# A change to a kernel

A Trainium2 kernel in Tile. Each change is traced through the code before it is run; then its result is given, and at the end why.

## The inputs

From the reference program:

~~~python
kernel_name = 'mk_adj_preln_d2_adj_512_aa432c'
def setup_inputs(seed: int = 0):
    np.random.seed(seed)
    _w = jnp.asarray
    def _rec_inputs():
        import jax
        import jax.numpy as jnp
        _gk = jax.random.key(seed)
        x = -0.0003929 + 0.9999 * jax.random.normal(jax.random.fold_in(_gk, 1), (32, 512, 512), jnp.float32)
        _w = (1.0 + jnp.arange(512, dtype=jnp.float32)) ** -0.5
        _w = _w / _w.mean()
        _pij = jnp.clip(0.03125 * _w[:, None] * _w[None, :], 0.0, 1.0)
        _a = jax.random.uniform(jax.random.fold_in(_gk, 2), (32, 512, 512)) < _pij
        _a = jnp.logical_or(_a, jnp.eye(512, dtype=bool))
        _af = _a.astype(jnp.float32)
        _af = _af * jax.random.uniform(jax.random.fold_in(_gk, 3), (32, 512, 512), jnp.float32, 0.05, 1)
        adj = _af
        _nm = jnp.ones((32, 512), dtype=bool)
        nodemask = jnp.where(_nm, 1.0, 0.0).astype(jnp.float32)
        return x, adj, nodemask
    x, adj, nodemask = _rec_inputs()
    def _L0_gnn_setup():
        import jax, jax.numpy as jnp
        import numpy as np
        EPS = 1e-06
        key = jax.random.key(seed)
        k1, k2, k3 = jax.random.split(key, 3)
        B, N, F, O = (8, 4096, 512, 512)
        x = jax.random.normal(k1, (B, N, F), dtype=jnp.float32)
        adj = jax.random.uniform(k2, (B, N, N), dtype=jnp.float32)
        W = jax.random.normal(k3, (O, 2 * F), dtype=jnp.float32) * (1.0 / np.sqrt(2 * F))
        return {'x': x, 'adj': adj, 'W': W}
    _L0_gnn_all = _L0_gnn_setup()
    _L0_gnn_in = {k: v for k, v in _L0_gnn_all.items() if k in ('W', )}
    del _L0_gnn_all
    def _L1_gnn_setup():
        import jax, jax.numpy as jnp
        import numpy as np
        B, N, IN_DIM, ATT_DIM = (2, 8192, 512, 512)
        key = jax.random.key(seed)
        k1, k2, k3, k4 = jax.random.split(key, 4)
        X = jax.random.normal(k1, (B, N, IN_DIM), dtype=jnp.float32)
        adj = jax.random.uniform(k2, (B, N, N), dtype=jnp.float32)
        mask = jnp.ones((B, N), dtype=jnp.float32)
        Wqk = jax.random.normal(k3, (IN_DIM, 2 * ATT_DIM), dtype=jnp.float32) / np.sqrt(IN_DIM)
        Wv = jax.random.normal(k4, (IN_DIM, IN_DIM), dtype=jnp.float32) / np.sqrt(IN_DIM)
        return {'X': X, 'adj': adj, 'mask': mask, 'Wqk': Wqk, 'Wv': Wv}
    _L1_gnn_all = _L1_gnn_setup()
    _L1_gnn_in = {k: v for k, v in _L1_gnn_all.items() if k in ('Wqk', 'Wv', )}
    del _L1_gnn_all
    return {
        "x": x,
        "adj": adj,
        "nodemask": nodemask,
        "L0_gnn_W": _L0_gnn_in["W"],
        "L1_gnn_Wqk": _L1_gnn_in["Wqk"],
        "L1_gnn_Wv": _L1_gnn_in["Wv"],
    }
~~~

## The kernel

This version passes the check below.

~~~python
import math
from contextlib import ExitStack
import concourse.bass as bass
import concourse.tile as tile
from concourse import mybir
from concourse.bass import ts
from concourse.masks import make_identity
from concourse._compat import with_exitstack
from concourse.bass_isa import ReduceOp
F32 = mybir.dt.float32
AF = mybir.ActivationFunctionType
ALU = mybir.AluOpType
AX = mybir.AxisListType
P = 128
DEG_EPS = 1e-6
LN_EPS = 1e-5
@with_exitstack
def kernel_body(
    ctx: ExitStack,
    tc: tile.TileContext,
    x: bass.AP,
    adj: bass.AP,
    nodemask: bass.AP,
    w0: bass.AP,
    wqk: bass.AP,
    wv: bass.AP,
    out: bass.AP,
):
    nc = tc.nc
    B, N, F = x.shape
    C = N // P
    H = F // 2
    Q = 4
    R = 32
    assert N == F == 512 and w0.shape[0] == F and wv.shape[1] == F and B > 3
    scale = 1.0 / math.sqrt(wqk.shape[1] // 2)
    const = ctx.enter_context(tc.tile_pool(name="const", bufs=1))
    big = ctx.enter_context(tc.tile_pool(name="big", bufs=1))
    small = ctx.enter_context(tc.tile_pool(name="small", bufs=2))
    dram = ctx.enter_context(tc.tile_pool(name="dram", bufs=2, space=bass.MemoryType.DRAM))
    ps_m = ctx.enter_context(tc.tile_pool(name="ps_m", bufs=8, space=bass.MemoryType.PSUM))
    LEFT = {1: 0, 2: 1, 3: 2, 4: 3, 5: 4, 6: 5, 7: 6}
    RIGHT = {1: 0, 2: 2, 3: 3, 4: 1, 5: 4, 6: 5, 7: 6}
    LEFT_IN = {1: 0, 2: 2, 3: 1, 4: 3, 5: 4, 6: 5, 7: 6}
    PLACE = {2: 0, 3: 1, 4: 2, 7: 3, 1: 4, 6: 5, 5: 6}
    AT = {p: j for j, p in PLACE.items()}
    ORDER = [1, 2, 6, 5, 7, 3, 4]
    def slots(tag, bufs, name, pool=None):
        return (pool or big).tile([P, 7, 2, H], F32, tag=tag, bufs=bufs, name=name)
    def block(name):
        return big.tile([P, 2, H], F32, tag="tmp", bufs=4, name=name)
    def mm_tile(name):
        return ps_m.tile([P, 2, H], F32, tag="m", name=name)
    def add(o, a, b, on=None):
        (on or nc.vector).tensor_tensor(o, a, b, op=ALU.add)
    def sub(o, a, b, on=None):
        (on or nc.vector).tensor_tensor(o, a, b, op=ALU.subtract)
    def copy(o, i):
        nc.scalar.activation(o, i, AF.Copy)
    def left_sums(s, on=None):
        return [
            lambda: add(s(4), s(2), s(3), on), lambda: sub(s(6), s(0), s(2), on),
            lambda: sub(s(5), s(4), s(0), on), lambda: sub(s(2), s(1), s(5), on),
        ]
    def right_sums(s, on=None):
        return [
            lambda: sub(s(4), s(1), s(0), on), lambda: sub(s(6), s(3), s(1), on),
            lambda: sub(s(5), s(3), s(4), on), lambda: sub(s(1), s(2), s(5), on),
        ]
    def of(t):
        return lambda i: t[:, i]
    def product(name, terms, place, finish):
        def m(k, p, first):
            n = 0
            for lt, rt in terms:
                right = rt(k)
                for rc in range(2):
                    for dk in range(2):
                        nc.tensor.matmul(
                            p[:, rc, :],
                            lt[:, LEFT[k], dk, ts(rc, P)],
                            right[:, dk, :],
                            start=first and n == 0,
                            stop=True,
                            skip_group_check=True,
                        )
                        n += 1
                yield
        pp = mm_tile(f"pp_{name}")
        yield from m(1, pp, True)
        c11 = place(0, 0)
        copy(c11, pp)
        pr = mm_tile(f"pr_{name}")
        yield from m(2, pr, True)
        finish(0, 0, c11, pr, c11)
        yield from m(6, pp, False)
        c12 = place(0, 1)
        copy(c12, pp)
        pq = mm_tile(f"pq_{name}")
        yield from m(5, pq, True)
        m5 = block(f"m5_{name}")
        copy(m5, pq)
        yield from m(7, pp, False)
        c22 = place(1, 1)
        copy(c22, pp)
        finish(1, 1, c22, m5, c22)
        yield from m(3, pq, False)
        finish(0, 1, c12, pq, c12)
        yield from m(4, pp, False)
        finish(1, 0, None, pp, None)
    def right(t):
        return lambda k: t[:, RIGHT[k]]
    def run(phase, n, plan):
        for i in range(n):
            if phase is not None:
                next(phase)
            for f in plan.get(i, []):
                f()
        if phase is not None:
            assert next(phase, "end") == "end"
    class Later:
        def __init__(self, tiles, c):
            self.tiles, self.c = tiles, c
        def __getitem__(self, k):
            return self.tiles[self.c][k]
    class Plan(dict):
        def at(self, n, f, *args):
            self.setdefault(n, []).append(lambda: f(*args))
    def by_rows(src):
        t = src.rearrange("(q c r) f -> q r c f", q=Q, c=C)
        return [t[q] for q in range(Q)]
    def load_rows(t, src):
        for q, rows in enumerate(by_rows(src)):
            nc.sync.dma_start(out=t[q * R:(q + 1) * R, :, :], in_=rows)
    def half_tile(name):
        return big.tile([P, 2, 512], F32, tag="n", bufs=2, name=name)
    def half_rows(t, src, h):
        for q, rows in enumerate(by_rows(src)):
            nc.sync.dma_start(out=t[q * R:(q + 1) * R, :, :], in_=rows[:, 2 * h:2 * h + 2, :])
    def exchange(src, name, t=None):
        if t is None:
            t = big.tile([P, 8, P], F32, tag="s", bufs=2, name=name)
        for q in range(Q):
            nc.sync.dma_start(out=t[q * R:(q + 1) * R, :, :], in_=src[:, :, ts(q, P)].rearrange("k r j -> r k j"))
        return t
    mhalf = const.tile([P, C], F32, name="mhalf")
    nc.vector.memset(mhalf, -0.5)
    identity = const.tile([P, P], F32, name="identity")
    make_identity(nc, identity)
    X, AT_, DEG, W, Y, H1M, H1T, U, TV = ({} for _ in range(9))
    def xu_tile(name):
        return big.tile([P, C * 512], F32, tag="xu", bufs=2, name=name)
    def load_x(b):
        t = xu_tile(f"xu_{b}")
        X[b] = t.rearrange("p (c f) -> p c f", c=C)
        U[b] = t.rearrange("p (k i f) -> p k i f", k=4, i=2)
        load_rows(X[b], x[b])
    def norm_tiles(name):
        k = name[0]
        mv = small.tile([P, C, 2], F32, tag=f"mv{k}", name=f"mv{name}")
        rstd = small.tile([P, C], F32, tag=f"rstd{k}", name=f"rstd{name}")
        nmr = small.tile([P, C], F32, tag=f"nmr{k}", name=f"nmr{name}")
        return mv, rstd, nmr
    def statistics(src, t, c, name):
        st = small.tile([P, 6], F32, tag="st", bufs=4, name=f"st{name}_{c}")
        nc.vector.bn_stats(st, src)
        nc.vector.bn_aggr(t[0][:, c, :], st)
    def variance(t, a=0, b=C):
        mv, rstd, nmr = t
        nc.vector.tensor_scalar(rstd[:, a:b], mv[:, a:b, 1], LN_EPS, None, op0=ALU.add)
        nc.gpsimd.tensor_tensor(rstd[:, a:b], rstd[:, a:b], mhalf[:, a:b], op=ALU.pow)
    def shift(t, a=0, b=C):
        mv, rstd, nmr = t
        nc.vector.scalar_tensor_tensor(
            nmr[:, a:b], mv[:, a:b, 0], -1.0, rstd[:, a:b], op0=ALU.mult, op1=ALU.mult
        )
    def normalize(o, i, t, c):
        nc.scalar.activation(o, i, AF.Relu, scale=t[1][:, c:c + 1], bias=t[2][:, c:c + 1])
    def scratch(tag, name):
        return dram.tile([C, P, 512], F32, tag=tag, name=name)
    def halves(d):
        return d.rearrange("(h c) (q r) j -> h (c q) r j", h=2, q=Q)
    class Turned:
        def __init__(self, tag, b):
            self.d = scratch(f"d{tag}", f"d{tag}_{b}")
            self.tag, self.b = tag, b
            self.s = {}
        def read(self, h):
            self.s[h] = exchange(halves(self.d)[h], f"s{self.tag}_{self.b}_{h}")
        def turn(self, h, dst):
            o = dst[:, 2 * h:2 * h + 2, :, :].rearrange("p a b (k r) -> p k (a b) r", r=R)
            nc.vector.transpose(o, self.s.pop(h).rearrange("p k (c r) -> p k c r", r=R))
        def turn_slot(self, h, a, slot):
            o = slot.rearrange("p (b k r) -> p k b r", b=2, r=R)
            nc.vector.transpose(o, self.s[h][:, :, ts(a, 2 * R)].rearrange("p k (c r) -> p k c r", r=R))
    class FrontH:
        def __init__(self, b):
            self.b = b
            self.to = Turned("hT", b)
            self.t = norm_tiles(f"0_{b}")
            self.n = {}
        def load(self, h, t=None):
            self.n[h] = half_tile(f"n_{self.b}_{h}") if t is None else t
            half_rows(self.n[h], x[self.b], h)
        def stats(self, c):
            statistics(self.n[c // 2][:, c % 2, :], self.t, c, f"0_{self.b}")
        def write(self, c):
            v = self.n[c // 2][:, c % 2, :]
            normalize(v, v, self.t, c)
            nc.sync.dma_start(out=self.to.d[c], in_=v)
        def turn(self, h):
            self.to.turn(h, hT)
        def sums(self, i):
            left_sums(of(hT))[i]()
    class FrontA:
        def __init__(self, b):
            self.b = b
            self.to = Turned("aT", b)
            DEG[b] = small.tile([P, C], F32, tag="deg", bufs=4, name=f"deg_{b}")
            self.rdeg = small.tile([P, C], F32, tag="rdeg", name=f"rdeg_{b}")
            self.n = {}
        def load(self, h):
            self.n[h] = half_tile(f"a_{self.b}_{h}")
            half_rows(self.n[h], adj[self.b], h)
        def sum(self, c):
            v = self.n[c // 2][:, c % 2, :]
            nc.scalar.activation(v, v, AF.Copy, accum_out=DEG[self.b][:, c:c + 1])
        def degrees(self, h):
            v = DEG[self.b][:, 2 * h:2 * h + 2]
            nc.vector.tensor_scalar(v, v, DEG_EPS, None, op0=ALU.max)
            nc.vector.reciprocal(self.rdeg[:, 2 * h:2 * h + 2], v)
        def factor(self):
            W[self.b] = small.tile([P, C], F32, tag="wd", bufs=3, name=f"wd_{self.b}")
            nc.gpsimd.tensor_tensor(W[self.b], DEG[self.b], mcol[:, :, self.b], op=ALU.mult)
        def write(self, c):
            v = self.n[c // 2][:, c % 2, :]
            nc.scalar.activation(v, v, AF.Copy, scale=self.rdeg[:, c:c + 1])
            nc.sync.dma_start(out=self.to.d[c], in_=v)
        def turn(self, h):
            if h == 0:
                AT_[self.b] = slots("aT", 1, f"aT_{self.b}")
            self.to.turn(h, AT_[self.b])
        def sums(self, i, on=None):
            left_sums(of(AT_[self.b]), on)[i]()
    class FrontH1:
        def __init__(self, b):
            self.b = b
            self.to = Turned("h1T", b)
            self.t = norm_tiles(f"1_{b}")
            self.x1 = dram.tile([2, P, 2, 2, H], F32, tag="dx1", name=f"dx1_{b}")
        def stats(self, c):
            statistics(X[self.b][:, c, :], self.t, c, f"1_{self.b}")
        def keep(self):
            for c in range(C):
                nc.sync.dma_start(
                    out=self.x1[c // 2][:, :, c % 2, :], in_=X[self.b][:, c, :].rearrange("p (a f) -> p a f", a=2)
                )
        def rows(self, c):
            return H1M[self.b][:, 2 * (c // 2):2 * (c // 2) + 2, c % 2, :]
        def write(self, c):
            if c == 0:
                H1M[self.b] = slots("yh", 1, f"h1m_{self.b}")
            normalize(self.rows(c), X[self.b][:, c, :].rearrange("p (a f) -> p a f", a=2), self.t, c)
            nc.sync.dma_start(out=self.to.d[c].rearrange("p (a f) -> p a f", a=2), in_=self.rows(c))
        def mask(self, c):
            nc.scalar.activation(self.rows(c), self.rows(c), AF.Copy, scale=mraw[:, c, self.b:self.b + 1])
        def masked_sums(self, i):
            right_sums(of(H1M[self.b]))[i]()
        def turn(self, h):
            if h == 0:
                H1T[self.b] = big.tile([P, 7, 7, P], F32, tag="h1T", bufs=1, name=f"h1T_{self.b}")
            for a in range(2):
                self.to.turn_slot(h, a, H1T[self.b][:, 2 * h + a, 0:4, :].rearrange("p i f -> p (i f)"))
        def sums(self, i):
            left_sums(lambda s: H1T[self.b][:, s, 0:4, :])[i]()
        def inner_sums(self, i, a, b):
            swap = {0: 0, 1: 2, 2: 1, 3: 3, 4: 4, 5: 5, 6: 6}
            left_sums(lambda s: H1T[self.b][:, a:b, swap[s], :])[i]()
    class Stream:
        def __init__(self):
            self.d = dram.tile([7, P, 2, H], F32, tag="dw1", bufs=1, name="dw1")
            self.tiles = []
            self.n = 0
        def load(self):
            k = ORDER[self.n % 7]
            t = big.tile([P, 2, H], F32, tag="w1", bufs=3, name=f"w1_{self.n}")
            nc.sync.dma_start(out=t, in_=self.d[RIGHT[k]])
            self.tiles.append((k, t))
            self.n += 1
        def take(self, k):
            want, t = self.tiles.pop(0)
            assert want == k
            return t
    def into(t):
        def finish(r, c, o, p, s):
            if s is None:
                copy(t[:, 2 * r + c, :, :], p)
            else:
                add(o, p, s)
        return (lambda r, c: t[:, 2 * r + c, :, :]), finish
    def layer0_y(b):
        y = Y[b] = slots("yh", 1, f"y_{b}")
        return product(f"y_{b}", [(hT, right(w2R))], *into(y))
    def layer0_out(b, w1):
        def place(r, c):
            return block(f"o_{b}_{r}{c}")
        def finish(r, c, o, p, s):
            dst = X[b][:, 2 * r:2 * r + 2, ts(c, H)]
            if s is not None:
                add(o, p, s)
                p = o
            nc.vector.scalar_tensor_tensor(dst, p, 0.0, dst, op0=ALU.max, op1=ALU.add)
        return product(f"o_{b}", [(hT, w1), (AT_[b], right(Y[b]))], place, finish)
    def layer1_u(b):
        return product(f"u_{b}", [(AT_[b], right(H1M[b]))], *into(U[b]))
    def layer1_tv(b):
        if b + 1 < B:
            t = big.tile([P, 4, 2, 7, P], F32, tag="tv", bufs=1, name=f"tv_{b}")
        else:
            t = wide.rearrange("p s a (b f) -> p (s a b) f", f=P).rearrange("p (o a i) f -> p o a i f", o=4, a=2)
        TV[b] = t
        left = H1T[b]
        def m(k, banks, first):
            for half in ((2, 1), (3, 0)):
                for n in half:
                    if first:
                        banks[n] = mm_tile(f"ptv_{b}_{k}_{n}")
                    for i, p in enumerate(range(2 * n, min(2 * n + 2, 7))):
                        j = AT[p]
                        nc.tensor.matmul(
                            banks[n][:, :, ts(i, P)],
                            left[:, LEFT[k], LEFT_IN[j], :],
                            mvR[:, RIGHT[k], RIGHT[j], :, :],
                            start=first and i == 0,
                            stop=True,
                            skip_group_check=True,
                        )
                yield half
        def part(o, n):
            return t[:, o, :, 2 * n:min(2 * n + 2, 7), :].rearrange("p a b f -> p a (b f)")
        def parts(k, banks, first, use):
            for half in m(k, banks, first):
                yield
                for n in half:
                    use(n, banks[n][:, :, 0:P * min(2, 7 - 2 * n)])
        def keep(o):
            return lambda n, p: copy(part(o, n), p)
        def plus(o):
            return lambda n, p: add(part(o, n), p, part(o, n))
        pp, pr, pq, m5 = {}, {}, {}, {}
        def keep5(n, p):
            m5[n] = block(f"m5_tv_{b}_{n}")[:, :, 0:P * min(2, 7 - 2 * n)]
            copy(m5[n], p)
        yield from parts(1, pp, True, keep(0))
        yield from parts(2, pr, True, plus(0))
        yield from parts(6, pp, False, keep(1))
        yield from parts(5, pq, True, keep5)
        yield from parts(7, pp, False, keep(3))
        for n in range(4):
            add(part(3, n), part(3, n), m5[n])
        yield from parts(3, pq, False, plus(1))
        yield from parts(4, pp, False, keep(2))
    class Post:
        def __init__(self, b, f1):
            self.b, self.f1 = b, f1
            self.acc = small.tile([P, C], F32, tag="acc", name=f"acc_{b}")
            self.w = small.tile([P, C], F32, tag="w", name=f"w_{b}")
            self.e = small.tile([P, C], F32, tag="e", name=f"e_{b}")
            self.sm = small.tile([P, C], F32, tag="sm", name=f"sm_{b}")
            for n in ("top", "gtop", "ntop", "es", "gs", "rs"):
                setattr(self, n, small.tile([P, 1], F32, tag=n, name=f"{n}_{b}"))
        def recombine(self, i, blocks, which):
            def s(j):
                return TV[self.b][:, blocks, which, PLACE[j], :]
            o, x1, x2 = [(2, 1, 2), (1, 1, 6), (5, 1, 5), (3, 5, 3), (6, 1, 7), (7, 5, 7), (4, 6, 4)][i]
            add(s(o), s(x1), s(x2))
        def row(self, c, which):
            r, i = c // 2, c % 2
            return TV[self.b][:, 2 * r:2 * r + 2, which, 2 * i:2 * i + 2, :].rearrange("p a b f -> p a (b f)")
        def dot(self, c):
            v = self.row(c, 0)
            u = U[self.b][:, 2 * (c // 2):2 * (c // 2) + 2, c % 2, :]
            nc.vector.scalar_tensor_tensor(
                v, v, 1.0, u, op0=ALU.mult, op1=ALU.mult, accum_out=self.acc[:, c:c + 1]
            )
        def scores(self):
            nc.vector.tensor_tensor(self.w, self.acc, W[self.b], op=ALU.mult)
            nc.vector.tensor_reduce(self.top, self.w, AX.X, ALU.max)
        def maximum(self):
            nc.gpsimd.partition_all_reduce(self.gtop, self.top, channels=P, reduce_op=ReduceOp.max)
        def shift(self):
            nc.vector.tensor_scalar(self.ntop, self.gtop, -1.0, None, op0=ALU.mult)
        def exponents(self):
            nc.scalar.activation(self.e, self.w, AF.Exp, bias=self.ntop)
        def row_sum(self):
            nc.vector.tensor_reduce(self.es, self.e, AX.X, ALU.add)
            nc.gpsimd.partition_all_reduce(self.gs, self.es, channels=P, reduce_op=ReduceOp.add)
        def weights(self):
            nc.vector.reciprocal(self.rs, self.gs)
            nc.vector.tensor_scalar(self.sm, self.e, self.rs, None, op0=ALU.mult)
        def apply(self, c):
            v = self.row(c, 1)
            nc.scalar.activation(v, v, AF.Copy, scale=self.sm[:, c:c + 1])
        def store(self, h):
            v = TV[self.b][:, 2 * h:2 * h + 2, 1, 0:4, :]
            nc.gpsimd.dma_start(
                out=v.rearrange("p a i f -> p a (i f)"), in_=self.f1.x1[h].rearrange("p a i f -> p a (i f)"),
                accum_op=ALU.add,
            )
            for q, dst in enumerate(by_rows(out[self.b])):
                for a in range(2):
                    nc.sync.dma_start(
                        out=dst[:, 2 * h:2 * h + 2, ts(a, H)],
                        in_=v[q * R:(q + 1) * R, a, :, :].rearrange("p (i j) f -> p i (j f)", i=2),
                    )
    wide = const.tile([P, 14, 2, H], F32, name="wide")
    w2R, hT = wide[:, 0:7], wide[:, 7:14]
    def weight_source(src):
        return src.rearrange("(k r) j -> k r j", r=R)
    def turn_right(t, h, k, dst):
        nc.vector.transpose(
            dst[:, 2 * k + h, :, :].rearrange("p b (k r) -> p k b r", r=R),
            t[:, :, ts(k, 2 * R)].rearrange("p k (c r) -> p k c r", r=R),
        )
    def turn_rows(t, h, dst, ordered):
        t = t.rearrange("p k (a r) -> p k a r", r=R)
        if ordered:
            for q in range(2):
                o = dst.rearrange("p a (c q r) -> p q c a r", c=C, q=Q)[:, 2 * h + q]
                nc.vector.transpose(o, t[:, q * 4:(q + 1) * 4, :, :])
        else:
            nc.vector.transpose(dst[:, :, ts(h, H)].rearrange("p a (k r) -> p k a r", r=R), t)
    mcol = const.tile([P, C, B], F32, name="mcol")
    mraw = const.tile([P, C, B], F32, name="mraw")
    def in_order(t):
        return t.rearrange("p (c q r) -> p q c r", c=C, q=Q)
    def natural(t):
        return t.rearrange("p (q c r) -> p q c r", c=C, q=Q)
    held = {}
    def turn_chunk(src, c, name):
        p = held[name, c] = mm_tile(f"{name}_{c}").rearrange("p a f -> p (a f)")
        for k in range(C):
            nc.tensor.transpose(p[:, ts(k, P)], src[:, ts(k, P)], identity)
    def keep_chunk(dst, c, name):
        copy(
            dst[:, 2 * (c // 2):2 * (c // 2) + 2, :, ts(c % 2, P)],
            held.pop((name, c)).rearrange("p (a b i) -> p a b i", a=2, b=2),
        )
    FH, FA, F1 = {}, {}, {}
    stream = Stream()
    mv_shape = [P, 7, 7, 2, P]
    def mv_tile(name):
        return big.tile(mv_shape, F32, tag="mv", bufs=1, name=name)
    def chain(p, f, n):
        p.at(n(0), f.stats, 2)
        p.at(n(0), shift, f.t, 0, 2)
        p.at(n(0), f.write, 0)
        p.at(n(1), f.stats, 3)
        p.at(n(1), variance, f.t, 2, 4)
        p.at(n(1), f.write, 1)
        p.at(n(2), shift, f.t, 2, 4)
        p.at(n(3), f.write, 2)
        p.at(n(3), f.mask, 0)
        p.at(n(4), f.write, 3)
        p.at(n(4), f.keep)
        p.at(n(4), f.mask, 1)
        p.at(n(5), f.masked_sums, 0)
        p.at(n(5), f.mask, 2)
        p.at(n(6), f.mask, 3)
    def start():
        load_x(0)
        s2 = [exchange(weight_source(w0[:, F:2 * F])[8 * h:8 * h + 8], f"sw2_{h}") for h in range(2)]
        fa = FA[0] = FrontA(0)
        fa.load(0)
        fa.load(1)
        room = mv_tile("room").rearrange("p s i a f -> p (s i a f)")
        def rows16(n):
            return room[:, n:n + 2048].rearrange("p (k f) -> p k f", f=P)
        w1R = room[:, 0:3584].rearrange("p (s b f) -> p s b f", s=7, b=2)
        s1 = exchange(weight_source(w0[:, 0:F]), "sw1", rows16(3584))
        fh = FH[1] = FrontH(1)
        for h in range(2):
            fh.load(h, room[:, 9728 + 1024 * h:9728 + 1024 * (h + 1)].rearrange("p (c f) -> p c f", c=2))
        sq = exchange(weight_source(wqk[:, 0:F]), "swq", rows16(5632))
        sk = exchange(weight_source(wqk[:, F:2 * F]), "swk", rows16(7680))
        late = big.tile([P, 7, 7, P], F32, tag="h1T", bufs=1, name="late").rearrange("p s i f -> p (s i f)")
        wqT = late[:, 0:2048].rearrange("p (c f) -> p c f", c=C)
        wkT = late[:, 2048:4096].rearrange("p (c f) -> p c f", c=C)
        mask_sb, mask_by = late[:B, 4096:4608], late[:B, 4608:5120]
        nc.sync.dma_start(out=mask_sb, in_=nodemask)
        wvN = xu_tile("wvN").rearrange("p (c f) -> p c f", c=C)
        load_rows(wvN, wv)
        t = norm_tiles("0_0")
        for c in range(C):
            statistics(X[0][:, c, :], t, c, "0_0")
        variance(t)
        shift(t)
        h0 = hT
        for h in range(2):
            for k in range(2):
                turn_right(s2[h], h, k, w2R)
        for c in range(C):
            v = block(f"h_{c}").rearrange("p a f -> p (a f)")
            nc.scalar.activation(
                in_order(v), natural(X[0][:, c, :]), AF.Relu, scale=t[1][:, c:c + 1], bias=t[2][:, c:c + 1]
            )
            turn_chunk(v, c, "h")
            if c > 0:
                keep_chunk(h0, c - 1, "h")
        keep_chunk(h0, 3, "h")
        r2, l0 = right_sums(of(w2R)), left_sums(of(h0))
        for f in r2[:3] + l0[:3] + r2[3:] + l0[3:]:
            f()
        a0 = AT_[0] = slots("aT", 1, "aT_0")
        rows = {}
        def scale_a(c):
            rows[c] = block(f"a_{c}").rearrange("p a f -> p (a f)")
            nc.scalar.activation(
                in_order(rows[c]), natural(fa.n[c // 2][:, c % 2, :]), AF.Copy, scale=fa.rdeg[:, c:c + 1]
            )
        fa.sum(0)
        fa.sum(1)
        p = Plan()
        p.at(0, fa.sum, 2)
        p.at(0, fa.degrees, 0)
        p.at(1, fa.sum, 3)
        r1 = right_sums(of(w1R))
        for h in range(2):
            for k in range(2):
                p.at(1 + h, turn_right, s1[:, 8 * h:8 * h + 8], h, k, w1R)
                p.at(3 + h, r1[2 * h + k])
        p.at(2, fa.degrees, 1)
        p.at(2, scale_a, 0)
        p.at(3, scale_a, 1)
        p.at(4, scale_a, 2)
        p.at(4, turn_chunk, Later(rows, 0), 0, "a")
        p.at(5, keep_chunk, a0, 0, "a")
        p.at(5, turn_chunk, Later(rows, 1), 1, "a")
        p.at(5, scale_a, 3)
        p.at(6, keep_chunk, a0, 1, "a")
        p.at(6, turn_chunk, Later(rows, 2), 2, "a")
        run(layer0_y(0), 7, p)
        for f in right_sums(of(Y[0])):
            f()
        fb = FA[1] = FrontA(1)
        p = Plan()
        p.at(0, keep_chunk, a0, 2, "a")
        p.at(0, turn_chunk, Later(rows, 3), 3, "a")
        p.at(1, keep_chunk, a0, 3, "a")
        p.at(1, fb.load, 0)
        p.at(2, fb.load, 1)
        la = left_sums(of(a0))
        for k in range(4):
            p.at(2 + k // 2, la[k])
        for c in range(C):
            p.at(3 + c, fh.stats, c)
            p.at(7 + c, fh.write, c)
        p.at(6, variance, fh.t)
        p[7].insert(0, lambda: shift(fh.t))
        p.at(7, lambda: nc.sync.dma_start(out=stream.d.rearrange("s p b f -> p s (b f)"), in_=w1R.rearrange("p s b f -> p s (b f)")))
        for h in range(2):
            for c in range(2):
                p.at(5 + 3 * h + c, fb.sum, 2 * h + c)
                p.at(9 + 2 * h + c, fb.write, 2 * h + c)
            p.at(7 + 3 * h, fb.degrees, h)
        p.at(7, turn_rows, sq[:, 0:8], 0, wqT, True)
        p.at(8, turn_rows, sq[:, 8:16], 1, wqT, True)
        p.at(9, turn_rows, sk[:, 0:8], 0, wkT, False)
        p.at(10, turn_rows, sk[:, 8:16], 1, wkT, False)
        p.at(10, fh.to.read, 0)
        p.at(11, fh.to.read, 1)
        def mask_order():
            nc.vector.tensor_copy(in_order(mask_by), natural(mask_sb))
        def mask_turn():
            m = held["pmk"] = mm_tile("pmk").rearrange("p a f -> p (a f)")[:, 0:C * B].rearrange("p (c b) -> p c b", c=C)
            for c in range(C):
                nc.tensor.transpose(m[:, c, :], mask_by[:, ts(c, P)], identity[:B, :B])
        def mask_keep():
            nc.scalar.activation(mcol, held["pmk"], AF.Copy, scale=scale)
            nc.scalar.activation(mraw, held["pmk"], AF.Copy)
        p.at(8, mask_order)
        f = F1[0] = FrontH1(0)
        p.at(12, f.stats, 0)
        p.at(12, f.stats, 1)
        p.at(13, variance, f.t, 0, 2)
        run(layer0_out(0, right(w1R)), 14, p)
        mv = mv_tile("mv")
        p = Plan()
        def multiply(d):
            m = held["m", d] = mm_tile(f"pm_{d}")
            for a in range(C):
                nc.tensor.matmul(
                    m.rearrange("p a f -> p (a f)"), wqT[:, a, ts(d, P)], wkT[:, a, :],
                    start=(a == 0), stop=(a == C - 1),
                )
        def place(d, which, src):
            copy(
                mv[:, 2 * (d // 2):2 * (d // 2) + 2, 2 * (d % 2):2 * (d % 2) + 2, which, :],
                src.rearrange("p (a b f) -> p a b f", a=2, b=2),
            )
        def outer(s):
            return mv[:, s, 0:4, :, :].rearrange("p i a f -> p (i a f)")
        def inner(s):
            return mv[:, :, s, :, :].rearrange("p s a f -> p s (a f)")
        p.at(2, mask_turn)
        p.at(4, mask_keep)
        for d in range(C):
            p.at(3 * d, multiply, d)
            p.at(1 + 3 * d, place, d, 1, wvN[:, d, :])
            p.at(3 * d + 3, lambda d=d: place(d, 0, held["m", d].rearrange("p a f -> p (a f)")))
        chain(p, f, lambda k: 2 * k)
        p.at(1, fh.turn, 0)
        p.at(3, fh.turn, 1)
        for k in range(4):
            p.at(4 + k, fh.sums, k)
        for k in range(3):
            p.at(13, f.masked_sums, k + 1)
        FH[2] = FrontH(2)
        p.at(4, FH[2].load, 0)
        p.at(6, FH[2].load, 1)
        run(None, 14, p)
        return [right_sums(outer)[k] for k in range(4)] + [right_sums(inner)[k] for k in range(4)], mv
    ends, middle, every = slice(0, 4, 3), slice(1, 3), slice(0, 4)
    engines = {
        mybir.EngineType.PE, mybir.EngineType.Activation, mybir.EngineType.DVE, mybir.EngineType.SP,
        mybir.EngineType.Pool,
    }
    with tc.manual_schedule(engines=engines):
        weights, mvR = start()
        post = None
        for i in range(B):
            more, last = i + 1 < B, i + 1 == B
            if i > 0:
                p = Plan()
                right_y = right_sums(of(Y[i]), nc.gpsimd)
                p.at(0, right_y[0])
                p.at(0, right_y[2])
                for k in (1, 3):
                    p.at(1 + k // 2, FA[i].sums, k, nc.gpsimd)
                    p.at(1 + k // 2, right_y[k])
                if i == 1:
                    for k, g in enumerate(weights[4:]):
                        p.at(k, g)
                    for c in range(C):
                        p.at(c, FA[2].write, c)
                    FH[3] = FrontH(3)
                    p.at(2, FH[3].load, 0)
                    p.at(4, FH[3].load, 1)
                f1 = F1[i - 1]
                p.at(0, f1.turn, 0)
                p.at(1, f1.turn, 1)
                if post is not None:
                    for k in (5, 6):
                        p.at(1, post.recombine, k, every, 1)
                    for c in range(C):
                        p.at(3 + c, post.apply, c)
                    p.at(5, post.store, 0)
                    p.at(7, post.store, 1)
                for k in range(4):
                    p.at(2 + k, f1.sums, k)
                for k in range(4):
                    p.at(5 + k, f1.inner_sums, k, 0, 7)
                for n in range(4):
                    p.at(2 * n + 1, stream.load)
                if i + 2 < B:
                    fh = FH[i + 2]
                    for c in range(C):
                        p.at(7 + c, fh.stats, c)
                        p.at([11, 12, 13, 13][c], fh.write, c)
                    p.at(10, variance, fh.t)
                    p[11].insert(0, lambda t=fh.t: shift(t))
                if more:
                    th = FH[i + 1]
                    p.at(7, th.to.read, 0)
                    p.at(8, th.to.read, 1)
                    p.at(11, th.turn, 0)
                f = F1[i] = FrontH1(i)
                p.at(12, f.stats, 0)
                p.at(12, f.stats, 1)
                p.at(13, variance, f.t, 0, 2)
                run(layer0_out(i, stream.take), 14, p)
                post = Post(i - 1, F1[i - 1])
                p = Plan()
                p.at(0, f.stats, 2)
                p.at(0, shift, f.t, 0, 2)
                p.at(0, f.stats, 3)
                p.at(1, variance, f.t, 2, 4)
                if last:
                    p.at(1, FA[i].factor)
                p.at(3, shift, f.t, 2, 4)
                for c in range(C):
                    p.at([2, 3, 5, 6][c], f.write, c)
                    p.at(7 + c, f.mask, c)
                p.at(6, f.keep)
                for k in range(4):
                    p.at([9, 11, 12, 12][k], f.masked_sums, k)
                if i + 2 < B:
                    fa = FA[i + 2] = FrontA(i + 2)
                    p.at(2, fa.load, 0)
                    p.at(3, fa.load, 1)
                if more:
                    p.at(3, th.turn, 1)
                exchanged = FA[i + 1] if more else f
                p.at(6, exchanged.to.read, 0)
                p.at(7, exchanged.to.read, 1)
                for k in range(7):
                    p.at(10 + k // 2, post.recombine, k, ends, 0)
                run(layer1_tv(i - 1), 14, p)
            p = Plan()
            if i == 0:
                for k, g in enumerate(weights[:4]):
                    p.at(k, g)
                fh = FH[2]
                for c in range(C):
                    p.at(c, fh.stats, c)
                    p.at([4, 5, 6, 6][c], fh.write, c)
                p.at(3, variance, fh.t)
                p[4].insert(0, lambda t=fh.t: shift(t))
                p.at(2, FA[1].to.read, 0)
                p.at(3, FA[1].to.read, 1)
                FA[2] = FrontA(2)
                p.at(5, FA[2].load, 0)
                p.at(6, FA[2].load, 1)
            elif more:
                for k in range(7):
                    p.at(k // 4, post.recombine, k, middle, 0)
                for c in range(C):
                    p.at(2 + c // 2, post.dot, c)
                p.at(4, post.scores)
                p.at(4, post.maximum)
                for k in range(4):
                    p.at(5 + k // 2, th.sums, k)
                p.at(6, post.shift)
                if i + 2 < B:
                    for c in range(C):
                        p.at(1 + c, fa.sum, c)
                    p.at(3, fa.degrees, 0)
                    p.at(5, fa.degrees, 1)
            else:
                p.at(0, f.turn, 0)
                p.at(1, f.turn, 1)
                for k in range(4):
                    p.at(2 + k // 2, f.sums, k)
                for k in range(4):
                    p.at(4 + k // 2, f.inner_sums, k, 0, 7)
            if more:
                p.at(5, load_x, i + 1)
            run(layer1_u(i), 7, p)
            if more:
                p = Plan()
                fb = FA[i + 1]
                p.at(0, fb.turn, 0)
                p.at(1, fb.turn, 1)
                p.at(2, fb.sums, 0)
                p.at(2, fb.sums, 2)
                if i > 0:
                    p.at(1, post.exponents)
                    p.at(2, post.row_sum)
                    p.at(4, post.weights)
                    for k in range(5):
                        p.at(3 + (k + 1) // 2, post.recombine, k, every, 1)
                p.at(2, FA[i].factor)
                if i + 2 < B:
                    fa = FA[i + 2]
                    for c in range(C):
                        if i == 0:
                            p.at(3 + c, fa.sum, c)
                        else:
                            p.at(c, fa.write, c)
                    if i == 0:
                        p.at(5, fa.degrees, 0)
                        p.at(6, fa.degrees, 1)
                if 0 < i and i + 3 < B:
                    FH[i + 3] = FrontH(i + 3)
                    p.at(4, FH[i + 3].load, 0)
                    p.at(5, FH[i + 3].load, 1)
                p.at(3, F1[i].to.read, 0)
                p.at(4, F1[i].to.read, 1)
                for n in range(3):
                    p.at(2 * n + 1, stream.load)
                run(layer0_y(i + 1), 7, p)
        final = Post(B - 1, F1[B - 1])
        p = Plan()
        for k in range(7):
            p.at(k // 4, post.recombine, k, middle, 0)
        for c in range(C):
            p.at(2 + c // 2, post.dot, c)
        p.at(4, post.scores)
        p.at(4, post.maximum)
        p.at(5, post.shift)
        p.at(6, post.exponents)
        p.at(7, post.row_sum)
        p.at(8, post.weights)
        for k in range(7):
            p.at(5 + k // 2, post.recombine, k, every, 1)
        for c in range(C):
            p.at(9 + c, post.apply, c)
        p.at(11, post.store, 0)
        p.at(13, post.store, 1)
        for n, blocks in ((10, ends), (12, slice(1, 2))):
            for k in range(7):
                p.at(n + k // 4, final.recombine, k, blocks, 0)
        p.at(13, final.dot, 0)
        p.at(13, final.dot, 1)
        run(layer1_tv(B - 1), 14, p)
        for k in range(7):
            final.recombine(k, slice(2, 3), 0)
        final.dot(2)
        final.dot(3)
        final.scores()
        final.maximum()
        for k in range(4):
            final.recombine(k, every, 1)
        final.shift()
        final.exponents()
        final.row_sum()
        for k in range(4, 7):
            final.recombine(k, every, 1)
        final.weights()
        for c in range(C):
            final.apply(c)
            if c % 2:
                final.store(c // 2)
_INS = ['x', 'adj', 'nodemask', 'L0_gnn_W', 'L1_gnn_Wqk', 'L1_gnn_Wv']
_OUTS = [((32, 512, 512), 'float32')]
def kernel(**inputs):
    import numpy as _np
    import concourse.bacc as _bacc
    import concourse.tile as _tile
    from concourse import mybir as _mybir
    from concourse.bass_utils import run_bass_kernel_spmd as _run
    nc = _bacc.Bacc("TRN2", target_bir_lowering=False, num_devices=1)
    arrays, args = {}, []
    for name in _INS:
        a = _np.ascontiguousarray(inputs[name])
        arrays[f"in_{name}_dram"] = a
        args.append(nc.dram_tensor(f"in_{name}_dram", a.shape, _mybir.dt.from_np(a.dtype), kind="ExternalInput").ap())
    for i, (shape, dtype) in enumerate(_OUTS):
        dt = _mybir.dt.from_np(_np.dtype(dtype))
        args.append(nc.dram_tensor(f"out_{i}_dram", shape, dt, kind="ExternalOutput").ap())
    with _tile.TileContext(nc) as tc:
        kernel_body(tc, *args)
    r = _run(nc, [arrays], core_ids=[0])
    got = tuple(r.results[0][f"out_{i}_dram"] for i in range(len(_OUTS)))
    return got[0]
~~~

## The check

Each version is built for the chip and then run in the instruction-level simulator with its race detector on. The run must end, and the outputs must be finite and agree with the reference within bounds. A version can fail by a data race, a semaphore race, a deadlock, NaN or inf, wrong values, a read of memory that it has not written, or a refusal by the build. The simulator fills memory that was never written with NaN and refuses most reads of bytes that still belong to an earlier tile. Tile gives a tile its slot at its first write; tiles of one tag take their slots in the order in which the code first writes them, while other ready work may be reordered; a deadlock over slots is found when the kernel is built.

## Change 1, to the kernel above

~~~diff
--- before.py
+++ after.py
@@ -369,11 +369,12 @@
             self.sm = small.tile([P, C], F32, tag="sm", name=f"sm_{b}")
             for n in ("top", "gtop", "ntop", "es", "gs", "rs"):
                 setattr(self, n, small.tile([P, 1], F32, tag=n, name=f"{n}_{b}"))
-        def recombine(self, i, blocks, which):
+            self.n = {}
+        def recombine(self, i, blocks, which, on=None):
             def s(j):
                 return TV[self.b][:, blocks, which, PLACE[j], :]
             o, x1, x2 = [(2, 1, 2), (1, 1, 6), (5, 1, 5), (3, 5, 3), (6, 1, 7), (7, 5, 7), (4, 6, 4)][i]
-            add(s(o), s(x1), s(x2))
+            add(s(o), s(x1), s(x2), on)
         def row(self, c, which):
             r, i = c // 2, c % 2
             return TV[self.b][:, 2 * r:2 * r + 2, which, 2 * i:2 * i + 2, :].rearrange("p a b f -> p a (b f)")
@@ -401,18 +402,24 @@
         def apply(self, c):
             v = self.row(c, 1)
             nc.scalar.activation(v, v, AF.Copy, scale=self.sm[:, c:c + 1])
-        def store(self, h):
-            v = TV[self.b][:, 2 * h:2 * h + 2, 1, 0:4, :]
+        def add_x1(self, h):
             nc.gpsimd.dma_start(
-                out=v.rearrange("p a i f -> p a (i f)"), in_=self.f1.x1[h].rearrange("p a i f -> p a (i f)"),
-                accum_op=ALU.add,
+                out=TV[self.b][:, 2 * h:2 * h + 2, 1, 0:4, :].rearrange("p a i f -> p a (i f)"),
+                in_=self.f1.x1[h].rearrange("p a i f -> p a (i f)"), accum_op=ALU.add,
             )
+        def load_x1(self, h):
+            self.n[h] = half_tile(f"x1_{self.b}_{h}")
+            nc.sync.dma_start(out=self.n[h], in_=self.f1.x1[h].rearrange("p a i f -> p a (i f)"))
+        def finish(self, c):
+            x1 = self.n[c // 2].rearrange("p a (i f) -> p a i f", i=2)[:, :, c % 2, :]
+            v = self.row(c, 1)
+            nc.vector.scalar_tensor_tensor(v, v, self.sm[:, c:c + 1], x1, op0=ALU.mult, op1=ALU.add)
+        def store(self, c):
+            v = self.row(c, 1)
             for q, dst in enumerate(by_rows(out[self.b])):
-                for a in range(2):
-                    nc.sync.dma_start(
-                        out=dst[:, 2 * h:2 * h + 2, ts(a, H)],
-                        in_=v[q * R:(q + 1) * R, a, :, :].rearrange("p (i j) f -> p i (j f)", i=2),
-                    )
+                nc.sync.dma_start(
+                    out=dst[:, c, :].rearrange("r (a f) -> r a f", a=2), in_=v[q * R:(q + 1) * R]
+                )
     wide = const.tile([P, 14, 2, H], F32, name="wide")
     w2R, hT = wide[:, 0:7], wide[:, 7:14]
     def weight_source(src):
@@ -560,9 +567,9 @@
         p.at(7, lambda: nc.sync.dma_start(out=stream.d.rearrange("s p b f -> p s (b f)"), in_=w1R.rearrange("p s b f -> p s (b f)")))
         for h in range(2):
             for c in range(2):
-                p.at(5 + 3 * h + c, fb.sum, 2 * h + c)
-                p.at(9 + 2 * h + c, fb.write, 2 * h + c)
-            p.at(7 + 3 * h, fb.degrees, h)
+                p.at(7 + 3 * h + c, fb.sum, 2 * h + c)
+                p.at([11, 12, 13, 13][2 * h + c], fb.write, 2 * h + c)
+            p.at(9 + 3 * h, fb.degrees, h)
         p.at(7, turn_rows, sq[:, 0:8], 0, wqT, True)
         p.at(8, turn_rows, sq[:, 8:16], 1, wqT, True)
         p.at(9, turn_rows, sk[:, 0:8], 0, wkT, False)
@@ -640,29 +647,35 @@
                     p.at(1 + k // 2, right_y[k])
                 if i == 1:
                     for k, g in enumerate(weights[4:]):
-                        p.at(k, g)
-                    for c in range(C):
-                        p.at(c, FA[2].write, c)
+                        p.at(3 + 2 * k, g)
+                    fa = FA[2]
+                    for h in range(2):
+                        for c in range(2):
+                            p.at(2 * h + c, fa.sum, 2 * h + c)
+                            p.at(4 + 2 * h + c, fa.write, 2 * h + c)
+                        p.at(2 + 2 * h, fa.degrees, h)
                     FH[3] = FrontH(3)
-                    p.at(2, FH[3].load, 0)
-                    p.at(4, FH[3].load, 1)
+                    p.at(6, FH[3].load, 0)
+                    p.at(8, FH[3].load, 1)
                 f1 = F1[i - 1]
+                if post is not None:
+                    for k in (5, 6):
+                        p.at(0, post.recombine, k, every, 1)
                 p.at(0, f1.turn, 0)
                 p.at(1, f1.turn, 1)
                 if post is not None:
-                    for k in (5, 6):
-                        p.at(1, post.recombine, k, every, 1)
                     for c in range(C):
-                        p.at(3 + c, post.apply, c)
-                    p.at(5, post.store, 0)
-                    p.at(7, post.store, 1)
+                        p.at(2 + c, post.apply, c)
+                        p.at([9, 9, 11, 11][c], post.store, c)
+                    p.at(3, post.add_x1, 0)
+                    p.at(5, post.add_x1, 1)
                 for k in range(4):
                     p.at(2 + k, f1.sums, k)
                 for k in range(4):
                     p.at(5 + k, f1.inner_sums, k, 0, 7)
                 for n in range(4):
                     p.at(2 * n + 1, stream.load)
-                if i + 2 < B:
+                if 1 < i and i + 2 < B:
                     fh = FH[i + 2]
                     for c in range(C):
                         p.at(7 + c, fh.stats, c)
@@ -671,8 +684,8 @@
                     p[11].insert(0, lambda t=fh.t: shift(t))
                 if more:
                     th = FH[i + 1]
-                    p.at(7, th.to.read, 0)
-                    p.at(8, th.to.read, 1)
+                    p.at(5, th.to.read, 0)
+                    p.at(6, th.to.read, 1)
                     p.at(11, th.turn, 0)
                 f = F1[i] = FrontH1(i)
                 p.at(12, f.stats, 0)
@@ -696,8 +709,15 @@
                     p.at([9, 11, 12, 12][k], f.masked_sums, k)
                 if i + 2 < B:
                     fa = FA[i + 2] = FrontA(i + 2)
-                    p.at(2, fa.load, 0)
-                    p.at(3, fa.load, 1)
+                    p.at(2 if i > 1 else 10, fa.load, 0)
+                    p.at(3 if i > 1 else 12, fa.load, 1)
+                if i == 1:
+                    fh = FH[3]
+                    for c in range(C):
+                        p.at(4 + c, fh.stats, c)
+                        p.at(9 + c, fh.write, c)
+                    p.at(7, variance, fh.t)
+                    p[9].insert(0, lambda t=fh.t: shift(t))
                 if more:
                     p.at(3, th.turn, 1)
                 exchanged = FA[i + 1] if more else f
@@ -708,19 +728,17 @@
                 run(layer1_tv(i - 1), 14, p)
             p = Plan()
             if i == 0:
-                for k, g in enumerate(weights[:4]):
-                    p.at(k, g)
                 fh = FH[2]
                 for c in range(C):
                     p.at(c, fh.stats, c)
-                    p.at([4, 5, 6, 6][c], fh.write, c)
                 p.at(3, variance, fh.t)
-                p[4].insert(0, lambda t=fh.t: shift(t))
+                p.at(4, shift, fh.t)
+                p.at(4, weights[0])
+                p.at(5, fh.write, 0)
+                p.at(6, fh.write, 1)
+                p.at(5, weights[1])
                 p.at(2, FA[1].to.read, 0)
                 p.at(3, FA[1].to.read, 1)
-                FA[2] = FrontA(2)
-                p.at(5, FA[2].load, 0)
-                p.at(6, FA[2].load, 1)
             elif more:
                 for k in range(7):
                     p.at(k // 4, post.recombine, k, middle, 0)
@@ -760,46 +778,44 @@
                     for k in range(5):
                         p.at(3 + (k + 1) // 2, post.recombine, k, every, 1)
                 p.at(2, FA[i].factor)
-                if i + 2 < B:
-                    fa = FA[i + 2]
+                if i == 0:
+                    p.at(0, fh.write, 2)
+                    p.at(1, fh.write, 3)
+                    p.at(4, weights[2])
+                    p.at(6, weights[3])
+                    FA[2] = FrontA(2)
+                    p.at(2, FA[2].load, 0)
+                    p.at(3, FA[2].load, 1)
+                elif i + 2 < B:
                     for c in range(C):
-                        if i == 0:
-                            p.at(3 + c, fa.sum, c)
-                        else:
-                            p.at(c, fa.write, c)
-                    if i == 0:
-                        p.at(5, fa.degrees, 0)
-                        p.at(6, fa.degrees, 1)
+                        p.at(c, fa.write, c)
                 if 0 < i and i + 3 < B:
                     FH[i + 3] = FrontH(i + 3)
-                    p.at(4, FH[i + 3].load, 0)
-                    p.at(5, FH[i + 3].load, 1)
+                    p.at(5, FH[i + 3].load, 0)
+                    p.at(6, FH[i + 3].load, 1)
                 p.at(3, F1[i].to.read, 0)
                 p.at(4, F1[i].to.read, 1)
                 for n in range(3):
-                    p.at(2 * n + 1, stream.load)
+                    p.at(0, stream.load)
                 run(layer0_y(i + 1), 7, p)
         final = Post(B - 1, F1[B - 1])
         p = Plan()
         for k in range(7):
-            p.at(k // 4, post.recombine, k, middle, 0)
+            p.at(k // 2, post.recombine, k, every, 1, nc.gpsimd)
+            p.at(1 + k // 2, post.recombine, k, middle, 0)
         for c in range(C):
-            p.at(2 + c // 2, post.dot, c)
-        p.at(4, post.scores)
-        p.at(4, post.maximum)
-        p.at(5, post.shift)
-        p.at(6, post.exponents)
-        p.at(7, post.row_sum)
-        p.at(8, post.weights)
-        for k in range(7):
-            p.at(5 + k // 2, post.recombine, k, every, 1)
-        for c in range(C):
-            p.at(9 + c, post.apply, c)
-        p.at(11, post.store, 0)
-        p.at(13, post.store, 1)
+            p.at(5 + c // 2, post.dot, c)
+        p.at(7, post.scores)
+        p.at(7, post.maximum)
+        p.at(2, final.load_x1, 0)
+        p.at(3, final.load_x1, 1)
         for n, blocks in ((10, ends), (12, slice(1, 2))):
             for k in range(7):
                 p.at(n + k // 4, final.recombine, k, blocks, 0)
+        p.at(12, post.shift)
+        p.at(12, post.exponents)
+        p.at(12, post.row_sum)
+        p.at(13, post.weights)
         p.at(13, final.dot, 0)
         p.at(13, final.dot, 1)
         run(layer1_tv(B - 1), 14, p)
@@ -809,18 +825,23 @@
         final.dot(3)
         final.scores()
         final.maximum()
-        for k in range(4):
+        for c in range(C):
+            post.apply(c)
+        for k in range(3):
             final.recombine(k, every, 1)
         final.shift()
         final.exponents()
         final.row_sum()
-        for k in range(4, 7):
+        for h in range(2):
+            post.add_x1(h)
+        for k in range(3, 7):
             final.recombine(k, every, 1)
         final.weights()
         for c in range(C):
-            final.apply(c)
-            if c % 2:
-                final.store(c // 2)
+            final.finish(c)
+            final.store(c)
+        for c in range(C):
+            post.store(c)
 _INS = ['x', 'adj', 'nodemask', 'L0_gnn_W', 'L1_gnn_Wqk', 'L1_gnn_Wv']
 _OUTS = [((32, 512, 512), 'float32')]
 def kernel(**inputs):
~~~

### Trace

1. The diff, in order.
   - `Post`: `self.n`, and `recombine` takes an engine. `store` splits into `add_x1` (accumulating DMA), `load_x1` (tag `n`), `finish` (DVE) and a per-chunk `store`.
   - `start`: `fb.sum/degrees/write` move to 7..11, 9 and 12, and 11, 12, 13, 13.
   - i ≥ 1, `layer0_out` plan: inner weight sums at 3, 5, 7, 9. At i=1, `FA[2]` sums, degrees and writes run at 0..7 and `FH[3].load` at 6 and 8. Post steps move, and `th.to.read` goes to 5 and 6 (tag `s`).
   - `layer1_tv` plan: at i=1, `fa.load` at 10 and 12 (tag `n`), `FH[3]` stats at 4..7 and writes at 9..12.
   - i=0, `layer1_u` and `layer0_y`: `FH[2]` writes are spread over both, `FA[2]` loads move to `layer0_y` 2 and 3, the outer sums spread out, and `stream.load` runs three times at 0.
   - The final phase is reordered, with a GpSimd `recombine`, `load_x1` and `finish`.

2. `start`. Does each `fb.write` follow its degree? p[9] has `degrees(0)` and p[12] has `degrees(1)`; the writes are at 11, 12, 13, 13. Sums 0,1 at 7,8 precede 9, and sums 2,3 at 10,11 precede 12. `FH[2].load` comes in the next plan, after both `a_1` halves have been written out. Closed.

3. Weight sums. Outer sums 0 and 1 run in `layer1_u(0)`, 2 and 3 in `layer0_y(1)`, and the inner ones at 3, 5, 7, 9 of `layer0_out(1)`. All are on DVE in list order, and `mvR` is first read by `layer1_tv(0)`, a later phase. Closed.

4. `stream.load` three times at 0 with `bufs=3`. At i=0 no `w1` tile exists yet. At i ≥ 1 all seven tiles were taken in the preceding `layer0_out(i)` (the 3 already loaded, then 4 loads at 1, 3, 5, 7, with takes at 0, 2, 4, ...). The load at 1 follows the matmuls of take 0. `dw1` is written at step 7 of `layer0_out(0)`. Closed.

5. Tag `s`, two slots. `f1.turn(0)` at 0 and `f1.turn(1)` at 1 are the last readers of the h1T halves, and `th.to.read` at 5 and 6 comes after them. At i=1 the `FH[2]` rows it reads were written in `layer1_u(0)` 5, 6 and `layer0_y(1)` 0, 1. Closed.

6. Tag `n`, `bufs=2`, walked by tile.
   - `n_2_0`, `n_2_1` (FH[2]): the last chunk writes are `layer0_y(1)` steps 0 and 1. `a_2_0`, `a_2_1` load at 2 and 3, after them.
   - `FA[2]` in `layer0_out(1)`: sums 0..3 at 0..3, degrees at 2 and 4, writes 0..3 at 4..7. `FH[3].load(0)` at 6 follows `write(1)` at 5, and `load(1)` at 8 follows `write(3)` at 7. Good so far.
   - `n_3_0`, `n_3_1` now hold both slots when the `layer1_tv(0)` plan of i=1 begins.

7. Who frees them? In that plan, `fa = FA[3]`, and the lines are added in this order:
   `p.at(2 if i > 1 else 10, fa.load, 0)`, then `p.at(3 if i > 1 else 12, fa.load, 1)`, and only afterwards, under `if i == 1`, `p.at(9 + c, fh.write, c)`.
   `Plan.at` appends and `run` executes each list front to back. So the relevant lists are:
   - p[9]: `shift` (inserted at front), ..., `fh.write(0)`.
   - p[10]: `f.mask(3)`, `fa.load(0)`, `fh.write(1)`, recombines.
   - p[11]: ..., `fh.write(2)`.
   - p[12]: ..., `fa.load(1)`, `fh.write(3)`, recombines.

8. Is chunk 1 really in the first half? `v = self.n[c // 2][:, c % 2, :]` gives c=1 → `n[0]`, column 1. So `n_3_0` is still to be read and rewritten by `normalize` on ScalarE, and read by `nc.sync.dma_start(out=self.to.d[c], in_=v)`, when `a_3_0` is first written by `nc.sync.dma_start` in `half_rows`. Both slots are taken: `n_3_1` has chunks 2 and 3 outstanding as well.

9. Could a reordering let `fh.write(1)` pass? The DMA in `write(1)` and the four loads of `a_3_0` are all issued from `nc.sync`, and the loads come first. The whole body sits in `tc.manual_schedule(engines=engines)` with SP, Activation, DVE, PE and Pool named, so the written order is what these queues carry. The first load needs a slot of tag `n`; the slot needs the release of `n_3_0`; the release depends on every accessor, including the store in `write(1)`; that store stands behind the load on SP. With the written order kept on SP, the later store cannot go out while the load waits. That is a cycle. The other slot gives no way out, since `n_3_1` waits for writes 2 and 3, which are later still.

10. Does the walk of tag `n` show such an overlap anywhere else? Every other pair in step 6 has the old tile's last chunk write before the new first write. At i > 1 the loads are at 2 and 3, while `FH[i+2]` writes end at 13 of the preceding `layer0_out`, so those close. Only i=1 has it, and a second time at p[12], where `fa.load(1)` precedes `fh.write(3)`.

11. Remaining places.
   - Loop stores: `post.apply(c)` at 2+c. `add_x1(0)` at 3 follows applies 0 and 1 (apply is appended to p[3] first), and `add_x1(1)` at 5 follows applies 2 and 3. The stores at 9 and 11 follow these, and the next `tv` tile begins in the next phase.
   - Final: `load_x1` gives `[P,2,512]` from `p a (i f)`, also 2×512. `finish` picks `i = c % 2`, as `keep` stored it. The operand `self.sm[:, c:c+1]` is `[P,1]` in SBUF, legal on DVE. `dst[:, c, :]` is `[32,512]`, matching `[32,2,256]`. `F1[31].keep` ran in the preceding `layer1_tv`.
   - The GpSimd `recombine` touches SBUF only.

   Nothing here fails before step 9.

12. Weighing. The cycle over the two `n` slots in the i=1 `layer1_tv` plan depends on no timing: it follows from the order of the appended calls. It is met at slot allocation, so the build should report a deadlock. The one doubt is whether `manual_schedule` leaves freedom to hoist the store; its engine list speaks against that.

Verdict before the run: it deadlocks (chance of passing: 5 in 100).

### Result

The version deadlocked.

~~~text
DeadlockException: Deadlock detected!
Tile a_3_0_1013 (needed by I-1014, InstDMACopy from kernel.py::139) is waiting for a slot of tag 'n' of pool 'big' (bufs=2); all of that tag's slots are held by n_3_0_794, n_3_1_821.
If the tiles on a line above must be live at the same time, raise bufs= for their tag or give some of them another tag.
  line 862, in kernel: with _tile.TileContext(nc) as tc:
~~~

## Trying a fix

Trace steps 7 to 9 found this fault: a_3_0, loaded at 10, waits for a slot of tag 'n' (bufs=2) held by n_3_0 and n_3_1. Each load must follow its half's last write, at 10 and at 12.

~~~diff
--- before.py
+++ after.py
@@ -710,6 +710,6 @@
                 if i + 2 < B:
                     fa = FA[i + 2] = FrontA(i + 2)
-                    p.at(2 if i > 1 else 10, fa.load, 0)
-                    p.at(3 if i > 1 else 12, fa.load, 1)
+                    p.at(2 if i > 1 else 11, fa.load, 0)
+                    p.at(3 if i > 1 else 13, fa.load, 1)
                 if i == 1:
                     fh = FH[3]
~~~

At i=1 the load at 11 follows fh.write(1) at 10, and the load at 13 follows fh.write(3) at 12, so each slot's last store precedes the waiting load on SP. Sums of FA[3] start only in layer1_u(1), and the 14-step run still executes step 13. No tile or buffer is added. The other moves under tags s, w1, tv and dx1 appear closed; a hidden fault in the reordered final phase is the remaining risk. Chance of passing: 90 in 100.

The patched version passed the check.

The run confirms that loads at 11 and 13 free the build of the deadlock and that the reordered final phase passes too; the patched version was not run on a chip. The patch cures the fault for the check. It gives up one step of head start for each `FA[3]` load at i=1 and nothing else of the change. Both lines were tested together, neither alone. The loads for `i > 1` need no mending.

## Why change 1 failed

A held slot is freed only after all accesses of its tile, and where the new tile can get no other slot of the tag, those must not be ordered behind the new tile's first write. The rule comes from the message and the code. Before the change, the `FH[3]` writes ended at 13 of `layer0_out(1)`, ahead of the `FA[3]` loads at 2 and 3 of the next plan.

On a chip. The build stops while the instructions are being ordered, so no program exists and nothing reaches a chip.

The trace in hindsight. Steps 7 to 9 decided it, and they hold: the written order at step 10 of the plan puts the load before a write that still uses the old tile. Step 1 of the trace lists the inner weight sums under i ≥ 1 and the three `stream.load` calls under i=0, while the code has the sums under `if i == 1` and the loads in each `layer0_y` plan of the loop; steps 3 and 4 treat both correctly.

The doubt left in step 12, whether `manual_schedule` would hoist the store past the load, is settled: the build found the deadlock. The second overlap that step 10 names was not reported by the failing run; the patched version does not have it, since that load stands at 13. The places closed in steps 2 to 6 and 11 stand unchanged in the patched version, which passed.

To carry over. When loads and last uses that share a two-slot tag are moved between step plans, list for each step the calls in append order, and check that every access of the tile whose slot is wanted comes before the new tile's first write, also within one step.
